# A change to a kernel

A Trainium2 kernel in raw Bass. Each change is traced through the code before it is run; then its result is given, and at the end why.

## The inputs

From the reference program:

~~~python
kernel_name = 'mk_adaln_ffn_d1_seqx_r4_36aad2'
~~~

The reference program's inputs, by name, type and shape:

~~~text
x: float32 [32, 64, 512]
itok_B_1_198: int32 [32]
L0_cond_weights: float32 [200, 64, 64]
L0_ffn_gate_W_packed: int32 [4096, 256]
L0_ffn_gate_scales: float32 [4096, 16]
L0_ffn_up_W_packed: int32 [4096, 256]
L0_ffn_up_scales: float32 [4096, 16]
L0_ffn_down_W_packed: int32 [512, 2048]
L0_ffn_down_scales: float32 [512, 128]
~~~

## The kernel

This version passes the check below. Parts that the changes do not touch are left out, as marked.

~~~python
from contextlib import ExitStack
import concourse.bass as bass
from concourse import mybir
F32 = mybir.dt.float32
F16 = mybir.dt.float16
I32 = mybir.dt.int32
U16 = mybir.dt.uint16
U32 = mybir.dt.uint32
ALU = mybir.AluOpType
ACT = mybir.ActivationFunctionType
AX = mybir.AxisListType
P = 128
G = 4
R = 32
N = 512
LO_UP = 2.0 ** 11
H_EXP = 12
W_EXP = 10
# ... lines 19 to 24 stand in the diff
GATE, UP, DOWN = range(3)
A11, A12, A22, S1, S2, S3, S4 = range(7)
FIRST21, FIRST22 = A22, S1
B11, B21, B22, T4, T1, T2, T3, B12 = range(8)
FACTORS = {1: (A11, B11), 2: (A12, B21), 3: (S4, B22), 4: (A22, T4), 5: (S1, T1), 6: (S2, T2), 7: (S3, T3)}
X, V, Z = range(3)
BANK_OF = {1: V, 6: V, 7: V, 4: V, 2: X, 5: Z, 3: Z}
OPENS = (1, 2, 5)
C22, C11, C21, C12 = range(4)
# ... lines 34 to 43 stand in the diff
FIRST_PRODUCT = {key: n for n, key in enumerate(k for k in FIRST_ORDER if type(k) is tuple)}
SUM = {key: n for n, key in enumerate((q, kind) for q in (C11, C22, C12) for kind in (GATE, UP))}
COPY = {key: n for n, key in enumerate((p, kind) for p in (1, 6, 7) for kind in (GATE, UP))}
KEPT_AT = {1: 0, 6: 1, 7: 2}
QUAD_AT = {C11: 0, C12: 1, C22: 2}
QUAD = {key: n for n, key in enumerate((C11, C22, C21, C12))}
# ... lines 50 to 56 stand in the diff
    SAMPLES, _, D = cond_w.shape
    MLP = gate_q.shape[0]
    TOK = B * D
    TT = TOK // P
    KC = H // P
# ... lines 62 to 64 left out
    SCALES = MLP * H // R // P
# ... lines 66 to 68 left out
    with ctx:
        def sb(name, shape, dt):
            return ctx.enter_context(nc.sbuf_tensor(name, shape, dt))
        def sem(name):
            return ctx.enter_context(nc.semaphore(name))
        acc = sb("acc", [P, TT, H], F32)
        hidden = sb("hidden", [P, 2, OPERANDS, 2, 2, N], F16)
# ... lines 76 to 82 left out
        shifted = sb("shifted", [P, 2, N], I32)
        codes = sb("codes", [P, 2, N], U16)
        w_row = sb("w_row", [P, 2, N], F32)
        w_col = sb("w_col", [P, 4, N], F32)
        w_sum = sb("w_sum", [P, 4, 2, P], F32)
# ... lines 88 to 104 stand in the diff
        inter_unit = sb("inter_unit", [P, 2], F32)
# ... lines 106 to 112 stand in the diff
        held = sb("held", [P, B], I32)
        chan = sb("chan", [P, TT], I32)
        row = sb("row", [P, TT], U32)
        bank = ctx.enter_context(nc.psum_tensor("bank", [P, 8, N], F32))
        all_scales = hidden[:, 1].rearrange("p o s k t -> p (o s k t)")[:, 0:2 * 3 * (SCALES + 1)].bitcast(
            F32).rearrange("p (k s) -> p k s", k=3)
        mix = split[:, 0, 1].rearrange("p q t -> p (q t)").bitcast(F32).rearrange("p (t d) -> p t d", d=D)
# ... lines 120 to 132 stand in the diff
        who_first_loaded = sem("who_first_loaded")
        who_first_held = sem("who_first_held")
        who_loaded = sem("who_loaded")
# ... lines 136 to 164 stand in the diff
        h_lo_done = [sem(f"h_lo_done{j}") for j in range(2)]
        mix_gathered = [sem(f"mix_gathered{k}") for k in range(TT)]
        mix_loaded = [sem(f"mix_loaded{k}") for k in range(4)]
# ... lines 168 to 209 left out
        def raw_of(j, which):
            s, t = {B11: (0, 0), B12: (0, 1), B21: (1, 0), B22: (1, 1)}[which]
            return raw[j][:, 2 * s:2 * s + 2, t * N:(t + 1) * N]
# ... lines 213 to 216 left out
        def operand_half(j, lo, which):
            if which == B12:
                return spare[(2 if j else 0) if not lo else (0 if j else 1)]
            return hidden[:, j, which, lo]
        def load_x(engine, k):
            tiles = slice(k * 2, k * 2 + 2)
            engine.dma_start(acc[:, tiles, :], x_tok[tiles].rearrange("t p h -> p t h")).then_inc(x_loaded[k], 16)
        def load_packed(engine, i, kind):
            words, scale = ((gate_q, gate_s), (up_q, up_s), (down_q, down_s))[kind]
            run = 2 if kind == DOWN else KC
            for g in range(G):
                to = slice(g * R, (g + 1) * R)
                if kind == DOWN:
                    w_from = words[:, i * (2 * G * HP) + g * 2 * HP:i * (2 * G * HP) + (g + 1) * 2 * HP]
                    s_from = scale[:, i * (2 * G) + g * 2:i * (2 * G) + (g + 1) * 2]
                else:
                    w_from = words[i * 2 * P:(i + 1) * 2 * P, g * KC * HP:(g + 1) * KC * HP]
                    s_from = scale[i * 2 * P:(i + 1) * 2 * P, g * KC:(g + 1) * KC]
                engine.dma_start(packed[to, kind, :].rearrange("r (b w) -> r b w", w=run * HP),
                                 w_from.rearrange("(b r) w -> r b w", r=R)).then_inc(packed_loaded[kind], 16)
                engine.dma_start(scales[to, kind, :].rearrange("r (b k) -> r b k", k=run),
                                 s_from.rearrange("(b r) k -> r b k", r=R)).then_inc(packed_loaded[kind], 16)
        def load_mix(sequencer, engine, b):
            tile, side = b // 2, b % 2
# ... lines 241 to 247 stand in the diff
            sp.dma_start(who_first[:, :], itok.rearrange("(o b) -> o b", o=1)).then_inc(who_first_loaded, 16)
            def load(i, kind):
                if i:
# ... lines 251 to 267 stand in the diff
                    load(i, kind)
            for t in range(TT):
                sp.wait_ge(acc_done, TILES * (UNITS - 2) + t + 1)
                sp.dma_start(out_tok[t], acc[:, t, :]).then_inc(stored, 16)
            sp.wait_ge(stored, 16 * TT)
        @block.gpsimd
        def _(pool):
# ... lines 275 to 285 left out
            def scale(i, kind, c):
# ... lines 287 to 295 left out
            def sums(i, kind):
                a1, a2 = (col(i, kind, c).rearrange("p (a k r) -> p k a r", k=KC, r=R) for c in range(2))
                s = [w_sum[:, n].rearrange("p k (a r) -> p k a r", r=R) for n in range(4)]
                done = 4 * (2 * (i - 1) + kind)
# ... lines 300 to 309 left out
            def weights_lo(i, kind):
# ... lines 311 to 326 left out
                nc.gpsimd.tensor_tensor(lo[:, S1:S4 + 1], w_sum[:, :], hi[:, S1:S4 + 1],
                                        ALU.subtract).then_inc(w_lo_done, 1)
                nc.gpsimd.tensor_tensor(
                    lo[:, A22].rearrange("p k (a r) -> p k a r", r=R), a2[:, 2:4],
                    hi[:, A22].rearrange("p k (a r) -> p k a r", r=R), ALU.subtract).then_inc(w_lo_done, 1)
            def down_lo(i, c):
                pool.wait_ge(w_hi_done, half(i, DOWN, c + 1))
                nc.gpsimd.tensor_tensor(
# ... lines 335 to 337 left out
                    ALU.subtract).then_inc(w_lo_done, 1)
            def hidden_lo(j, which):
                pool.wait_ge(h_hi_done[j], operand(which))
                if j and which == B12:
                    pool.wait_ge(product_done, products_before(1))
# ... lines 343 to 349 stand in the diff
            for u in range(UNITS):
                i = u // 2 + 1
                if u == 0:
                    scale(0, DOWN, 0)
                    scale(0, DOWN, 1)
# ... lines 355 to 394 left out
        @block.scalar
        def _(act):
            act.dma_start(who[:, :], itok.rearrange("(o b) -> o b", o=1).to_broadcast([P, B])
# ... lines 398 to 422 stand in the diff
                    act.wait_ge(w_sum_done, 4 * (2 * (i - 1) + kind) + 4)
                    nc.scalar.activation(hi[:, S1:S4 + 1], w_sum[:, :], ACT.Copy).then_inc(w_hi_done, 1)
                    return
                act.wait_ge(w_col_done, piece(i, kind, stage - 1) + 1)
                if i >= 2:
                    act.wait_ge(product_done, products_before(2 * (i - 1)))
                a = col(i, kind, stage - 1).rearrange("p (a k r) -> p k a r", k=KC, r=R)
                if stage == 1 or i == 0:
                    first_block = A11 if stage == 1 else FIRST21
                    nc.scalar.activation(hi[:, first_block:first_block + 2].rearrange("p o k (a r) -> p (o k) a r", r=R), a,
                                         ACT.Copy).then_inc(w_hi_done, 1)
                else:
                    nc.scalar.activation(hi[:, A22].rearrange("p k (a r) -> p k a r", r=R), a[:, 2:4],
                                         ACT.Copy).then_inc(w_hi_done, 1)
            def down_hi(i, c):
                act.wait_ge(w_col_done, piece(i, DOWN, c) + 1)
                if i >= 2:
                    act.wait_ge(tile_done, TILES * 2 * (i - 1))
                to = (slice(None), i % 2, 0, slice(None), slice(c * 256, (c + 1) * 256))
# ... lines 442 to 445 left out
                nc.scalar.activation(w_down[:, i % 2, 2, :, c * 256:(c + 1) * 256], w_down[to], ACT.Copy,
                                     scale=1.0 / LO_UP).then_inc(w_small_done, 1)
            def keep_product(u, n, kind):
# ... lines 449 to 453 left out
                if n == 7:
                    act.wait_ge(inter_lo_done if kind == GATE else inter_done, quad(u - 1, C22))
                nc.scalar.activation(part[:, kind, KEPT_AT[n], :], product_bank(kind, n), ACT.Copy).then_inc(kept_done, 1)
            def gelu(u, q):
                unit = gate_unit[:, u % 2:u % 2 + 1]
                if u < 2 or q == C21:
                    act.wait_ge(product_done, product(u, GATE, 4 if u >= 2 else q))
                    if u:
                        act.wait_ge(inter_lo_done, quad(u - 1, q))
                    to = first[:, :] if q == C21 else part[:, GATE, QUAD_AT[q], :]
                    nc.scalar.activation(to, quad_bank(GATE, q), ACT.Gelu_apprx_tanh, scale=unit).then_inc(gelu_done, 1)
                    return
                act.wait_ge(sum_done, summed(u, q, GATE))
                nc.scalar.activation(part[:, GATE, QUAD_AT[q], :], part[:, GATE, QUAD_AT[q], :], ACT.Gelu_apprx_tanh,
                                     scale=unit).then_inc(gelu_done, 1)
            def inter_hi(u, q):
                act.wait_ge(inter_done, quad(u, q))
                if u >= 2:
                    act.wait_ge(tile_done, TILES * (u - 1))
                source = first[:, :] if q == C21 else part[:, GATE, QUAD_AT[q], :]
# ... lines 474 to 523 stand in the diff
            weights_hi(1, GATE, 2)
            gelu(0, C22)
            hidden_hi(0, T1)
            hidden_hi(0, T2)
            inter_hi(0, C12)
            hidden_hi(0, T3)
            hidden_hi(0, T4)
# ... lines 531 to 538 stand in the diff
            weights_hi(1, UP, 1)
            inter_hi(1, C21)
            weights_hi(1, UP, 2)
            gelu(1, C12)
            weights_hi(1, UP, 3)
# ... lines 544 to 591 left out
        def _(dve):
            dve.wait_ge(who_first_loaded, 16)
            nc.vector.tensor_scalar(held_first[:, :], who_first[:, :], 0.0, float(SAMPLES - 1), ALU.max,
                                    ALU.min).then_inc(who_first_held, 1)
# ... lines 596 to 599 left out
            dve.wait_ge(chan_made, 2)
            for b in range(2):
                side = slice(b * C, (b + 1) * C)
# ... lines 603 to 609 stand in the diff
            def shift(i, kind, t):
                dve.wait_ge(packed_loaded[kind], (i + 1) * (16 * LOADS))
                if i or kind:
                    dve.wait_ge(codes_done, 3 * i + kind)
                source = packed[:, kind, :]
                if kind != DOWN:
                    source = source.rearrange("p (a c w) -> p c a w", a=G, c=2)
                    to = shifted[:, t, :].rearrange("p (c a w) -> p c a w", a=G, c=2)
                else:
                    to = shifted[:, t, :]
# ... lines 620 to 628 left out
            def scale_units(i, kind):
                source = scales[:, kind, :]
                if kind != DOWN:
                    source = source.rearrange("p (a c k) -> p c a k", a=G, c=2)
                    to = scale_now[:, kind, :].rearrange("p (c a k) -> p c a k", a=G, c=2)
                else:
                    to = scale_now[:, kind, :]
                nc.vector.tensor_scalar(to, source, w_factor[:, kind:kind + 1], None, ALU.mult).then_inc(scale_done, 1)
            def scale(i, kind, c):
                dve.wait_ge(codes_done, 3 * i + kind + 1)
                dve.wait_ge(scale_done, 3 * i + kind + 1)
                nc.vector.tensor_tensor(
# ... lines 641 to 643 left out
                    ALU.mult).then_inc(w_row_done, 1)
            def turn(i, kind, c):
# ... lines 646 to 651 left out
                elif i:
                    dve.wait_ge(w_lo_done, half(i - 1, UP, last_stage(i - 1)))
                if kind == DOWN:
                    source, to = w_row[:, c, :], w_col[:, n % 4, :]
                else:
# ... lines 657 to 684 stand in the diff
                nc.vector.tensor_scalar(h_square[:, one], h_top[:, one], h_top[:, one],
                                        2.0 ** -(INTER_EXP + DOWN_EXP), ALU.mult, ALU.mult).then_inc(h_square_done, 1)
                dve.wait_ge(h_factor_done, j + 1)
                nc.vector.scalar_tensor_tensor(
                    inter_unit[:, one], h_factor[:, one],
                    LO_UP * 2.0 ** (INTER_EXP - 2 * (H_EXP + W_EXP) - CODE_EXP), w_factor[:, 0:1], ALU.mult, ALU.mult)
                dve.wait_ge(h_square_done, j + 1)
                nc.vector.tensor_tensor(down_unit[:, one], h_square[:, one], w_product[:, :],
                                        ALU.mult).then_inc(units_ready, 1)
            def differences(j, both):
# ... lines 695 to 701 stand in the diff
                    nc.vector.tensor_tensor(t2, b22, t1, ALU.subtract).then_inc(t_done[j], 1)
# ... lines 703 to 715 stand in the diff
                dve.wait_ge(kept_done, copied(u, copy, kind))
                whole = part[:, kind, QUAD_AT[q], :]
                nc.vector.tensor_tensor(whole, product_bank(kind, n), whole, ALU.add).then_inc(sum_done, 1)
            def inter(u, q):
                dve.wait_ge(gelu_done, quad(u, q))
                unit = inter_unit[:, u % 2:u % 2 + 1]
                gate = first[:, :] if q == C21 else part[:, GATE, QUAD_AT[q], :]
                if u < 2 or q == C21:
                    dve.wait_ge(product_done, product(u, UP, 4 if u >= 2 else q))
                    up = quad_bank(UP, q)
                else:
                    dve.wait_ge(sum_done, summed(u, q, UP))
                    up = part[:, UP, QUAD_AT[q], :]
                nc.vector.scalar_tensor_tensor(gate, gate, unit, up, ALU.mult, ALU.mult).then_inc(inter_done, 1)
            def inter_lo(u, q):
                dve.wait_ge(inter_hi_done, quad(u, q))
                source = first[:, :] if q == C21 else part[:, GATE, QUAD_AT[q], :]
                nc.vector.scalar_tensor_tensor(split[:, 1, u % 2, q, :], split[:, 0, u % 2, q, :], -LO_UP, source,
                                               ALU.mult, ALU.add).then_inc(inter_lo_done, 1)
            def add_down(u, k):
                dve.wait_ge(tile_done, TILES * u + k + 1)
# ... lines 737 to 801 stand in the diff
            hidden_lo(1, B21)
            inter_lo(0, C21)
            turn(1, GATE, 0)
            turn(1, GATE, 1)
# ... lines 806 to 841 left out
            for u in range(2, UNITS):
# ... lines 843 to 895 left out
                if more and not even:
                    turn(i, DOWN, 1)
                add_down(u - 1, 7)
                inter_lo(u, C12)
            for k in range(TILES):
# ... lines 901 to 924 stand in the diff
            def thrice(ps, terms, opens):
                for n, (a_hi, a_lo, b_hi, b_lo, b_hi_for_lo) in enumerate(terms):
                    nc.tensor.matmul(ps, a_hi, b_hi, start=(opens and n == 0), stop=False, skip_group_check=True)
                    nc.tensor.matmul(ps, a_hi, b_lo, start=False, stop=False, skip_group_check=True)
                    made = nc.tensor.matmul(ps, a_lo, b_hi_for_lo, start=False, stop=(n == len(terms) - 1),
                                            skip_group_check=True)
                return made
            def multiply(u, kind, n):
                i, j = u // 2, u % 2
                a, b = FACTORS[n]
                if n == 1:
                    pe.wait_ge(gelu_done if kind == GATE else inter_done, quad(u - 1, C21))
                elif n in (2, 5) and u == 2:
                    pe.wait_ge(gelu_done if kind == GATE else inter_done, quad(1, C22 if n == 2 else C12))
                elif n in (2, 5):
                    pe.wait_ge(sum_done, summed(u - 1, C11 if n == 2 else C12, kind))
                elif n in (6, 7, 4):
                    pe.wait_ge(kept_done, copied(u, {6: 1, 7: 6, 4: 7}[n], kind))
                else:
                    pe.wait_ge(sum_done, summed(u, C22, kind))
# ... lines 945 to 948 left out
                thrice(product_bank(kind, n),
                       [(w_hi[:, i % 2, kind, a, kc], w_lo[:, i % 2, kind, a, kc],
                         hidden[:, j, b, 0, kc], hidden[:, j, b, 1, kc], hidden[:, j, b, 0, kc])
# ... lines 952 to 958 stand in the diff
                if j == 0:
                    pe.wait_ge(w_lo_done, half(0, kind, 1 if q in (C11, C12) else 2))
                for a, b in TERMS[q]:
                    if b in (B11, B21):
                        pe.wait_ge(h_early_lo_done[j], 1 if b == B11 else 2)
                    else:
                        pe.wait_ge(h_lo_done[j], LATE[b] + 1)
                thrice(quad_bank(kind, q),
                       [(w_hi[:, 0, kind, a, kc], w_lo[:, 0, kind, a, kc], operand_half(j, 0, b)[:, kc],
                         operand_half(j, 1, b)[:, kc], operand_half(j, 0, b)[:, kc])
                        for a, b in TERMS[q] for kc in range(2)], True).then_inc(product_done, 1)
            def down(u, k):
# ... lines 971 to 974 left out
                quads = (C11, C21) if k < 4 else (C12, C22)
                if k % 4 == 0:
# ... lines 977 to 983 stand in the diff
                thrice(down_bank(k),
                       [(split[:, 0, u % 2, q, tokens], split[:, 1, u % 2, q, tokens],
# ... lines 986 to 1027 stand in the diff
                else:
                    down(0, what)
            for u in range(2, UNITS):
                for what in UNIT_ORDER:
# ... lines 1032 to 1048 left out
        args.append(nc.dram_tensor(name, a.shape, mybir.dt.from_np(a.dtype), kind="ExternalInput").ap())
# ... lines 1050 to 1052 left out
~~~

## The check

Each version is built for the chip and then run in the instruction-level simulator with its race detector on. The run must end, and the outputs must be finite and agree with the reference within bounds. A version can fail by a data race, a semaphore race, a deadlock, NaN or inf, wrong values, a read of memory that it has not written, or a refusal by the build. The simulator fills memory that was never written with NaN and refuses most reads of bytes that still belong to an earlier tile.

## Change 1, to the kernel above

~~~diff
--- before.py
+++ after.py
@@ -19,6 +19,7 @@
 DOWN_EXP = 12
 INTER_EXP = -13
 LEAST = 2.0 ** -60
+LEAST_FACTOR = 2.0 ** -40
 EXP_BITS = 0x7F800000
 CODE_MASK = 0x8E00
 CODE_EXP = 14
@@ -34,10 +35,11 @@
 QUAD_BANK = {C11: X, C21: V, C12: Z, C22: X}
 TERMS = {C11: ((A11, B11), (A12, B21)), C21: ((FIRST21, B11), (FIRST22, B21)),
          C12: ((A11, B12), (A12, B22)), C22: ((FIRST21, B12), (FIRST22, B22))}
+BOUND = 2.0 * 64.0
 UNIT_ORDER = ((GATE, 1), (UP, 1), 0, (GATE, 2), (UP, 2), 1, (GATE, 6), (UP, 6), 2, (GATE, 7), (UP, 7), 3,
               (GATE, 5), (UP, 5), 4, (GATE, 4), (UP, 4), 5, (GATE, 3), (UP, 3), 6, 7)
-FIRST_ORDER = ((GATE, C11), "last tiles", (GATE, C21), "turn", (UP, C11), "spread", (UP, C21), (GATE, C12),
-               (GATE, C22), (UP, C12), (UP, C22))
+FIRST_ORDER = ("tiles 0", (GATE, C11), (GATE, C21), "tiles 1", "tiles 2", "turn", (UP, C11), "spread", (UP, C21),
+               "tiles 3", (GATE, C12), (GATE, C22), (UP, C12), (UP, C22))
 SECOND_ORDER = (0, 1, (GATE, C11), (GATE, C21), 2, (UP, C11), 3, (UP, C21), 4, (GATE, C12), 5, (GATE, C22), 6,
                 (UP, C12), 7, (UP, C22))
 PRODUCT = {key: n for n, key in enumerate(k for k in UNIT_ORDER if type(k) is tuple)}
@@ -50,7 +52,7 @@
 FIRST_QUAD = {key: n for n, key in enumerate((C11, C21, C12, C22))}
 SPLIT = {key: n for n, key in enumerate((B11, B21, B12, B22, T1, T2, T3, T4))}
 LATE = {key: n for n, key in enumerate((B12, B22, T1, T2, T3, T4))}
-H_ORDER = (4, 5, 0, 1, 6, 7, 2, 3)
+H_BANKS = (((0, 1), (2, 3), (4, 5), (6, 7)), ((2, 3), (6, 7), (2, 5), (6, 7)))
 DIRECT, PRODUCTS, SUMS, QUADS, TILES, OPERANDS = 8, 14, 6, 4, 8, 7
 def build(nc, x, itok, cond_w, gate_q, gate_s, up_q, up_s, down_q, down_s, out):
     B, C, H = x.shape
@@ -88,17 +90,16 @@
         part = sb("part", [P, 2, 3, N], F32)
         first = sb("first", [P, N], F32)
         h_full = sb("h_full", [P, KC, 2 * N], F32)
-        w_max = sb("w_max", [P, 3], F32)
-        w_top = sb("w_top", [P, 3], F32)
+        most = sb("most", [P, 7], F32)
+        top = sb("top", [P, 7], F32)
         w_factor = sb("w_factor", [P, 3], F32)
-        h_max = sb("h_max", [P, 2, TILES // 2 + 1], F32)
-        h_most = sb("h_most", [P, 2], F32)
+        x_max = sb("x_max", [P, 2, TILES // 2 + 1], F32)
+        mix_max = sb("mix_max", [P, 2, 2], F32)
         behind = sb("behind", [P, P], I32)
         identity = sb("identity", [P, P], F32)
-        ones = sb("ones", [3, P], F32)
-        w_largest = sb("w_largest", [3, 1], F32)
-        w_diagonal = sb("w_diagonal", [3, 3], F32)
-        h_largest = sb("h_largest", [1, 2], F32)
+        ones = sb("ones", [5, P], F32)
+        largest = sb("largest", [5, 2], F32)
+        diagonal = sb("diagonal", [5, 2, 5], F32)
         h_top = sb("h_top", [P, 2], F32)
         h_factor = sb("h_factor", [P, 2], F32)
         gate_unit = sb("gate_unit", [P, 2], F32)
@@ -106,7 +107,7 @@
         down_unit = sb("down_unit", [P, 2], F32)
         h_square = sb("h_square", [P, 2], F32)
         w_product = sb("w_product", [P, 1], F32)
-        warm = sb("warm", [3, P], F32)
+        warm = sb("warm", [5, P], F32)
         who_first = sb("who_first", [1, B], I32)
         held_first = sb("held_first", [1, B], I32)
         who = sb("who", [P, B], I32)
@@ -120,13 +121,14 @@
         raw = [h_full, hidden[:, 1, T4:].rearrange("p o s k t -> p (o s k t)").bitcast(F32).rearrange(
             "p (k t) -> p k t", k=KC)]
         spare = [part[:, UP, n, :].bitcast(F16).rearrange("p (k t) -> p k t", k=2) for n in range(3)]
-        rows_ps, all_ps = bank[:, 7, 0:P], bank[:, 7, P:P + 3]
+        rows_ps, all_ps = bank[:, 7, 0:P], bank[:, 7, P:P + 5]
+        w_top = top[:, 0:3]
         def product_bank(kind, n):
             return bank[:, kind * 3 + BANK_OF[n], :]
         def quad_bank(kind, q):
             return bank[:, kind * 3 + QUAD_BANK[q], :]
-        def half_bank(n, b):
-            return bank[:, 2 * n + b, :].rearrange("p (k i d) -> p k i d", k=KC, i=2)
+        def half_bank(j, n, b):
+            return bank[:, H_BANKS[j][n][b], :].rearrange("p (k i d) -> p k i d", k=KC, i=2)
         def down_bank(k):
             return bank[:, 6 + k % 2, :]
         x_loaded = [sem(f"x_loaded{k}") for k in range(TT // 2)]
@@ -136,29 +138,27 @@
         chan_made = sem("chan_made")
         who_held = sem("who_held")
         row_made = sem("row_made")
-        scales_loaded = sem("scales_loaded")
+        scales_loaded = [sem(f"scales_loaded{k}") for k in range(3)]
         least_set = sem("least_set")
         w_max_done = sem("w_max_done")
+        x_max_done = sem("x_max_done")
+        mix_max_done = sem("mix_max_done")
+        bound_done = sem("bound_done")
         behind_made = sem("behind_made")
         identity_made = sem("identity_made")
-        w_max_turned = sem("w_max_turned")
-        w_largest_done = sem("w_largest_done")
-        w_diagonal_done = sem("w_diagonal_done")
-        w_top_done = sem("w_top_done")
-        w_power_done = sem("w_power_done")
+        most_turned = sem("most_turned")
+        largest_done = sem("largest_done")
+        diagonal_done = sem("diagonal_done")
+        top_spread = sem("top_spread")
+        power_done = sem("power_done")
         w_factor_done = sem("w_factor_done")
         h_ready = sem("h_ready")
         h_full_done = sem("h_full_done")
-        h_max_done = sem("h_max_done")
-        h_most_done = sem("h_most_done")
-        h_most_turned = sem("h_most_turned")
-        h_largest_done = sem("h_largest_done")
         h_top_done = sem("h_top_done")
-        h_power_done = sem("h_power_done")
         h_factor_done = sem("h_factor_done")
         h_square_done = sem("h_square_done")
         units_ready = sem("units_ready")
-        h_scaled_done = [sem(f"h_scaled_done{j}") for j in range(2)]
+        h_scaled_done = sem("h_scaled_done")
         t_done = [sem(f"t_done{j}") for j in range(2)]
         h_hi_done = [sem(f"h_hi_done{j}") for j in range(2)]
         h_early_lo_done = [sem(f"h_early_lo_done{j}") for j in range(2)]
@@ -241,7 +241,7 @@
             sample = sequencer.value_load(held_first[0:1, b:b + 1], min_val=0, max_val=SAMPLES - 1)
             engine.dma_start(mix[side * C:(side + 1) * C, tile, :],
                              cond_w[bass.ds(sample, 1)].rearrange("o c d -> (o c) d")
-                             ).then_inc(mix_loaded[tile - 4], 16)
+                             ).then_inc(mix_loaded[tile], 16)
         block = ctx.enter_context(nc.Block())
         @block.sync
         def _(sp):
@@ -251,17 +251,24 @@
                     sp.wait_ge(shift_done, 6 * (i - 1) + 2 * kind + 2)
                     sp.wait_ge(scale_done, 3 * (i - 1) + kind + 1)
                 load_packed(nc.sync, i, kind)
-            for k in (2, 0, 3, 1):
+            def load_scales(kind):
+                sp.dma_start(all_scales[:, kind, 0:SCALES],
+                             (gate_s, up_s, down_s)[kind].rearrange("(p n) k -> p (n k)", p=P)
+                             ).then_inc(scales_loaded[kind], 16)
+            load_x(nc.sync, 0)
+            load_scales(GATE)
+            sp.wait_ge(who_first_held, 1)
+            for b in (0, 1):
+                load_mix(sp, nc.sync, b)
+            for k in (1, 2, 3):
                 load_x(nc.sync, k)
-            for kind, scale in enumerate((gate_s, up_s, down_s)):
-                sp.dma_start(all_scales[:, kind, 0:SCALES],
-                             scale.rearrange("(p n) k -> p (n k)", p=P)).then_inc(scales_loaded, 16)
+            load_scales(UP)
+            load_scales(DOWN)
+            load_packed(nc.sync, 0, GATE)
             load_x(nc.sync, 4)
-            load_x(nc.sync, 5)
-            load_packed(nc.sync, 0, GATE)
-            load_x(nc.sync, 6)
             load_packed(nc.sync, 0, UP)
-            load_x(nc.sync, 7)
+            for k in (5, 6, 7):
+                load_x(nc.sync, k)
             load_packed(nc.sync, 0, DOWN)
             for i in range(1, PAIRS):
                 for kind in (GATE, UP, DOWN):
@@ -343,7 +350,7 @@
                 nc.gpsimd.tensor_tensor(operand_half(j, 1, which), scaled_of(j, which), operand_half(j, 0, which),
                                         ALU.subtract).then_inc(h_lo_done[j], 1)
             pool.wait_ge(row_made, 2)
-            for t in (0, 1, 2, 3) + tuple(range(TILES, TT)):
+            for t in range(4, TT):
                 gather(t, mix_gathered[t])
             weights_lo(0, GATE)
             weights_lo(0, UP)
@@ -398,25 +405,32 @@
                           ).then_inc(who_loaded, 16)
             def keep_half(j, n, b):
                 act.wait_ge(h_ready, TILES * j + 2 * n + b + 1)
-                t = 2 * n if j else H_ORDER[2 * n]
-                nc.scalar.activation(
-                    raw[j][:, :, t * P:(t + 2) * P].rearrange("p k (i b d) -> p k i b d", i=2, b=2)[:, :, :, b],
-                    half_bank(n, b), ACT.Copy).then_inc(h_full_done, 1)
+                to = raw[j][:, :, 2 * n * P:2 * (n + 1) * P].rearrange("p k (i b d) -> p k i b d", i=2, b=2)[:, :, :, b]
+                if j:
+                    nc.scalar.activation(to, half_bank(j, n, b), ACT.Copy).then_inc(h_full_done, 1)
+                else:
+                    nc.scalar.activation(to, half_bank(j, n, b), ACT.Copy,
+                                         scale=h_factor[:, 0:1]).then_inc(h_full_done, 1)
             def hidden_hi(j, which):
-                if which in (B11, B21):
+                if j and which in (B11, B21):
+                    act.wait_ge(h_full_done, TILES + 4)
                     nc.scalar.activation(operand_half(j, 0, which), raw_of(j, which), ACT.Copy,
                                          scale=h_factor[:, j:j + 1]).then_inc(h_hi_done[j], 1)
                     return
-                if which in (B12, B22):
-                    act.wait_ge(h_scaled_done[j], 1 if which == B12 else 2)
+                if j and which in (B12, B22):
+                    act.wait_ge(h_scaled_done, 1 if which == B12 else 2)
+                elif which in (B11, B21, B12, B22):
+                    act.wait_ge(h_full_done, TILES // 2 if which in (B11, B21) else TILES)
                 else:
                     act.wait_ge(t_done[j], 4 if j else {T1: 1, T2: 2, T3: 3, T4: 4}[which])
                 nc.scalar.activation(operand_half(j, 0, which), scaled_of(j, which), ACT.Copy).then_inc(h_hi_done[j], 1)
-            def rescale(j, which):
+            def rescale(which):
                 if which in (B11, B21):
-                    act.wait_ge(h_early_lo_done[j], 1 if which == B11 else 2)
-                nc.scalar.activation(raw_of(j, which), raw_of(j, which), ACT.Copy,
-                                     scale=h_factor[:, j:j + 1]).then_inc(h_scaled_done[j], 1)
+                    act.wait_ge(h_early_lo_done[1], 1 if which == B11 else 2)
+                else:
+                    act.wait_ge(h_full_done, 2 * TILES)
+                nc.scalar.activation(raw_of(1, which), raw_of(1, which), ACT.Copy,
+                                     scale=h_factor[:, 1:2]).then_inc(h_scaled_done, 1)
             def weights_hi(i, kind, stage):
                 hi = w_hi[:, i % 2, kind]
                 if stage == 3:
@@ -474,50 +488,47 @@
                 nc.scalar.activation(split[:, 0, u % 2, q, :], source, ACT.Copy,
                                      scale=1.0 / LO_UP).then_inc(inter_hi_done, 1)
             act.wait_ge(who_first_held, 1)
-            for b in range(8, 16):
+            for b in range(2, 8):
                 load_mix(act, nc.scalar, b)
             act.wait_ge(identity_made, 1)
             nc.scalar.activation(warm[:, :], ones[:, :], ACT.Gelu_apprx_tanh)
+            act.wait_ge(h_factor_done, 1)
             keep_half(0, 0, 0)
             keep_half(0, 0, 1)
             keep_half(0, 1, 0)
             keep_half(0, 1, 1)
+            hidden_hi(0, B11)
+            hidden_hi(0, B21)
             weights_hi(0, GATE, 1)
             keep_half(0, 2, 0)
             keep_half(0, 2, 1)
-            weights_hi(0, GATE, 2)
             keep_half(0, 3, 0)
             keep_half(0, 3, 1)
+            weights_hi(0, GATE, 2)
             keep_half(1, 0, 0)
             keep_half(1, 0, 1)
+            act.wait_ge(units_ready, 1)
+            gelu(0, C11)
             weights_hi(0, UP, 1)
-            act.wait_ge(h_factor_done, 1)
-            hidden_hi(0, B11)
-            hidden_hi(0, B21)
+            gelu(0, C21)
+            weights_hi(0, UP, 2)
+            hidden_hi(0, B12)
+            hidden_hi(0, B22)
             keep_half(1, 1, 0)
             keep_half(1, 1, 1)
-            weights_hi(0, UP, 2)
-            for which in (B12, B22):
-                rescale(0, which)
-                hidden_hi(0, which)
             keep_half(1, 2, 0)
             keep_half(1, 2, 1)
-            act.wait_ge(units_ready, 1)
-            gelu(0, C11)
-            keep_half(1, 3, 0)
-            keep_half(1, 3, 1)
-            rescale(0, B11)
             down_hi(0, 0)
             down_hi(0, 1)
-            gelu(0, C21)
             inter_hi(0, C11)
             act.wait_ge(h_factor_done, 2)
             hidden_hi(1, B11)
             hidden_hi(1, B21)
-            rescale(0, B21)
             inter_hi(0, C21)
+            keep_half(1, 3, 0)
+            keep_half(1, 3, 1)
             for which in (B12, B22):
-                rescale(1, which)
+                rescale(which)
                 hidden_hi(1, which)
             gelu(0, C12)
             weights_hi(1, GATE, 1)
@@ -531,8 +542,8 @@
             inter_hi(0, C22)
             act.wait_ge(units_ready, 2)
             gelu(1, C11)
-            rescale(1, B11)
-            rescale(1, B21)
+            rescale(B11)
+            rescale(B21)
             weights_hi(1, GATE, 3)
             gelu(1, C21)
             inter_hi(1, C11)
@@ -603,7 +614,8 @@
                 nc.vector.scalar_tensor_tensor(row[side, :], held[side, :].rearrange("p (t b) -> p b t", b=2)[:, b],
                                                float(C), chan[side, :], ALU.mult, ALU.add).then_inc(row_made, 1)
             nc.vector.memset(all_scales[:, :, SCALES:], LEAST).then_inc(least_set, 1)
-            nc.vector.memset(h_max[:, :, TILES // 2:], LEAST).then_inc(least_set, 1)
+            nc.vector.memset(x_max[:, :, TILES // 2:], LEAST_FACTOR).then_inc(least_set, 1)
+            nc.vector.memset(mix_max[:, :, 1:], LEAST_FACTOR).then_inc(least_set, 1)
             nc.vector.memset(ones[:, :], 1.0).then_inc(identity_made, 1)
             dve.wait_ge(behind_made, 1)
             nc.vector.tensor_scalar(identity[:, :], behind[:, :], 0.0, None, ALU.is_equal).then_inc(identity_made, 1)
@@ -657,28 +669,50 @@
                     source = w_row[:, c, :].rearrange("p (a r k) -> p a k r", k=KC, r=R)
                     to = w_col[:, n % 4, :].rearrange("p (a k r) -> p a k r", k=KC, r=R)
                 nc.vector.transpose(to, source).then_inc(w_col_done, 1)
-            def largest_h(j, k):
-                dve.wait_ge(h_full_done, TILES * j + 2 * k + 2)
-                t = 2 * k if j else H_ORDER[2 * k]
-                nc.vector.tensor_reduce(h_max[:, j, k:k + 1], raw[j][:, :, t * P:(t + 2) * P],
-                                        AX.XY, ALU.max, apply_absolute_value=True).then_inc(h_max_done, 1)
-            def most_h(j):
-                dve.wait_ge(h_max_done, TILES // 2 * (j + 1))
-                nc.vector.tensor_reduce(h_most[:, j:j + 1], h_max[:, j, :], AX.X, ALU.max).then_inc(h_most_done, 1)
-            def h_across(j):
-                dve.wait_ge(h_most_turned, j + 1)
-                nc.vector.tensor_reduce(h_largest[:, j:j + 1], rows_ps[0:1], AX.X, ALU.max).then_inc(h_largest_done, 1)
-            def power(top, n, done, count):
-                nc.vector.tensor_scalar(top.bitcast(I32), all_ps[:, 0:n].bitcast(I32), EXP_BITS, None,
-                                        ALU.bitwise_and).then_inc(done, 1)
-                dve.wait_ge(done, count)
+            def largest_scale(kind):
+                dve.wait_ge(scales_loaded[kind], 16)
+                nc.vector.tensor_reduce(most[:, kind:kind + 1], all_scales[:, kind, :], AX.X, ALU.max,
+                                        apply_absolute_value=True).then_inc(w_max_done, 1)
+            def largest_x(j, k):
+                dve.wait_ge(x_loaded[TILES // 2 * j + k], 16)
+                tiles = slice(TILES * j + 2 * k, TILES * j + 2 * k + 2)
+                nc.vector.tensor_reduce(x_max[:, j, k:k + 1], acc[:, tiles, :], AX.XY, ALU.max,
+                                        apply_absolute_value=True).then_inc(x_max_done, 1)
+            def largest_mix(j):
+                for t in range(TILES * j, TILES * (j + 1)):
+                    if t < 4:
+                        dve.wait_ge(mix_loaded[t], 16 * 2)
+                    else:
+                        dve.wait_ge(mix_gathered[t], 16)
+                nc.vector.tensor_reduce(mix_max[:, j, 0:1], mix[:, TILES * j:TILES * (j + 1), :], AX.XY, ALU.max,
+                                        apply_absolute_value=True).then_inc(mix_max_done, 1)
+            def bounds(j):
+                to = 3 + 2 * j
+                dve.wait_ge(x_max_done, TILES // 2 * (j + 1))
+                nc.vector.tensor_reduce(most[:, to:to + 1], x_max[:, j, :], AX.X, ALU.max).then_inc(bound_done, 1)
+                dve.wait_ge(mix_max_done, j + 1)
+                nc.vector.tensor_reduce(most[:, to + 1:to + 2], mix_max[:, j, :], AX.X, ALU.max).then_inc(bound_done, 1)
+            def across(j):
+                n = 2 if j else 5
+                dve.wait_ge(most_turned, j + 1)
+                nc.vector.tensor_reduce(largest[0:n, j:j + 1], rows_ps[0:n], AX.X, ALU.max).then_inc(largest_done, 1)
+                dve.wait_ge(largest_done, j + 1)
+                nc.vector.tensor_scalar(diagonal[0:n, j, 0:n], identity[0:n, 0:n], largest[0:n, j:j + 1], None,
+                                        ALU.mult).then_inc(diagonal_done, 1)
+            def power(j):
+                n = 2 if j else 5
+                dve.wait_ge(top_spread, j + 1)
+                nc.vector.tensor_scalar(top[:, 5 * j:5 * j + n].bitcast(I32), all_ps[:, 0:n].bitcast(I32), EXP_BITS, None,
+                                        ALU.bitwise_and).then_inc(power_done, 1)
+                dve.wait_ge(power_done, j + 1)
             def inverse(to, top, exp, done):
                 nc.vector.tensor_scalar(to.bitcast(I32), top.bitcast(I32), -1.0,
                                         float((254 + exp) << 23), ALU.mult, ALU.add).then_inc(done, 1)
             def h_units(j):
-                one = slice(j, j + 1)
+                one, of = slice(j, j + 1), 3 + 2 * j
+                nc.vector.tensor_scalar(h_top[:, one], top[:, of:of + 1], top[:, of + 1:of + 2], BOUND,
+                                        ALU.mult, ALU.mult).then_inc(h_top_done, 1)
                 dve.wait_ge(h_top_done, j + 1)
-                power(h_top[:, one], 1, h_power_done, j + 1)
                 inverse(h_factor[:, one], h_top[:, one], H_EXP, h_factor_done)
                 nc.vector.tensor_scalar(gate_unit[:, one], h_top[:, one], w_top[:, 0:1], 2.0 ** -(H_EXP + W_EXP),
                                         ALU.mult, ALU.mult)
@@ -695,7 +729,8 @@
                 b11, b12, b21, b22 = (raw_of(j, which) for which in (B11, B12, B21, B22))
                 t1, t2, t3, t4 = (difference(which) for which in (T1, T2, T3, T4))
                 if both == (T1, T2):
-                    dve.wait_ge(h_scaled_done[j], 3)
+                    if j:
+                        dve.wait_ge(h_scaled_done, 3)
                     dve.wait_ge(h_lo_done[0], 6 if j else LATE[B22] + 1)
                     nc.vector.tensor_tensor(t1, b12, b11, ALU.subtract).then_inc(t_done[j], 1)
                     dve.wait_ge(t_done[j], 1)
@@ -703,13 +738,18 @@
                     return
                 dve.wait_ge(t_done[j], 2)
                 nc.vector.tensor_tensor(t3, t2, b11, ALU.subtract).then_inc(t_done[j], 1)
-                dve.wait_ge(h_scaled_done[j], 4)
+                if j:
+                    dve.wait_ge(h_scaled_done, 4)
                 nc.vector.tensor_tensor(t4, b21, t2, ALU.subtract).then_inc(t_done[j], 1)
             def hidden_lo(j, which):
                 dve.wait_ge(h_hi_done[j], operand(which))
-                nc.vector.scalar_tensor_tensor(
-                    operand_half(j, 1, which), raw_of(j, which), h_factor[:, j:j + 1], operand_half(j, 0, which),
-                    ALU.mult, ALU.subtract).then_inc(h_early_lo_done[j], 1)
+                if j:
+                    nc.vector.scalar_tensor_tensor(
+                        operand_half(j, 1, which), raw_of(j, which), h_factor[:, j:j + 1], operand_half(j, 0, which),
+                        ALU.mult, ALU.subtract).then_inc(h_early_lo_done[j], 1)
+                else:
+                    nc.vector.tensor_tensor(operand_half(j, 1, which), raw_of(j, which), operand_half(j, 0, which),
+                                            ALU.subtract).then_inc(h_early_lo_done[j], 1)
             def sum_of(u, q, kind):
                 n, copy = {C11: (2, 1), C22: (5, 7), C12: (3, 6)}[q]
                 dve.wait_ge(product_done, product(u, kind, n))
@@ -737,65 +777,60 @@
                 tile = acc[:, u % 2 * TILES + k, :]
                 nc.vector.scalar_tensor_tensor(tile, down_bank(k), down_unit[:, u % 2:u % 2 + 1], tile,
                                                ALU.mult, ALU.add).then_inc(acc_done, 1)
-            dve.wait_ge(scales_loaded, 16 * 3)
-            dve.wait_ge(least_set, 2)
-            nc.vector.tensor_reduce(w_max[:, :], all_scales, AX.X, ALU.max,
-                                    apply_absolute_value=True).then_inc(w_max_done, 1)
-            largest_h(0, 0)
-            dve.wait_ge(w_max_turned, 1)
-            nc.vector.tensor_reduce(w_largest[:, :], rows_ps[0:3], AX.X, ALU.max).then_inc(w_largest_done, 1)
-            dve.wait_ge(w_largest_done, 1)
-            nc.vector.tensor_scalar(w_diagonal[:, :], identity[0:3, 0:3], w_largest[:, :], None,
-                                    ALU.mult).then_inc(w_diagonal_done, 1)
+            dve.wait_ge(least_set, 3)
+            largest_x(0, 0)
+            largest_scale(GATE)
+            largest_x(0, 1)
+            largest_x(0, 2)
+            largest_x(0, 3)
+            largest_scale(UP)
+            largest_scale(DOWN)
+            largest_mix(0)
+            bounds(0)
+            across(0)
             shift(0, GATE, 0)
             shift(0, GATE, 1)
             mask(0, GATE)
-            dve.wait_ge(w_top_done, 1)
-            power(w_top[:, :], 3, w_power_done, 1)
+            power(0)
             for kind, exp in ((GATE, W_EXP), (UP, W_EXP), (DOWN, DOWN_EXP)):
                 inverse(w_factor[:, kind:kind + 1], w_top[:, kind:kind + 1], exp + CODE_EXP, w_factor_done)
             nc.vector.tensor_scalar(w_product[:, :], w_top[:, 0:1], w_top[:, 1:2], w_top[:, 2:3],
                                     ALU.mult, ALU.mult)
             dve.wait_ge(w_factor_done, 3)
+            h_units(0)
             scale_units(0, GATE)
             scale(0, GATE, 0)
             turn(0, GATE, 0)
-            largest_h(0, 1)
             scale(0, GATE, 1)
             turn(0, GATE, 1)
-            largest_h(0, 2)
+            hidden_lo(0, B11)
+            hidden_lo(0, B21)
             shift(0, UP, 0)
             shift(0, UP, 1)
-            largest_h(0, 3)
-            most_h(0)
             mask(0, UP)
             scale_units(0, UP)
-            h_across(0)
             scale(0, UP, 0)
             turn(0, UP, 0)
             scale(0, UP, 1)
-            h_units(0)
             turn(0, UP, 1)
-            hidden_lo(0, B11)
-            hidden_lo(0, B21)
-            largest_h(1, 0)
+            for k in range(TILES // 2):
+                largest_x(1, k)
+            largest_mix(1)
+            bounds(1)
             shift(0, DOWN, 0)
             shift(0, DOWN, 1)
             mask(0, DOWN)
             scale_units(0, DOWN)
-            largest_h(1, 1)
+            across(1)
             shift(1, GATE, 0)
             shift(1, GATE, 1)
-            largest_h(1, 2)
             turn(0, DOWN, 0)
+            inter(0, C11)
+            power(1)
+            h_units(1)
             turn(0, DOWN, 1)
             mask(1, GATE)
             scale_units(1, GATE)
-            largest_h(1, 3)
-            most_h(1)
-            h_across(1)
-            inter(0, C11)
-            h_units(1)
             inter_lo(0, C11)
             hidden_lo(1, B11)
             inter(0, C21)
@@ -901,24 +936,33 @@
                 add_down(UNITS - 1, k)
         @block.tensor
         def _(pe):
-            def turn_max(maxima, n, made, count, turned):
-                pe.wait_ge(made, count)
-                nc.tensor.matmul(rows_ps[0:n], maxima, identity[:, :], start=True, stop=True).then_inc(turned, 1)
-            def spread(top, n, made, count, done):
-                pe.wait_ge(made, count)
-                nc.tensor.matmul(all_ps[:, 0:n], ones[0:n, :], top, start=True, stop=True).then_inc(done, 1)
+            def turn_most(j):
+                n = 2 if j else 5
+                pe.wait_ge(bound_done, 2 * (j + 1))
+                pe.wait_ge(w_max_done, 3)
+                if j:
+                    pe.wait_ge(h_full_done, TILES + 4)
+                nc.tensor.matmul(rows_ps[0:n], most[:, 5 * j:5 * j + n], identity[:, :],
+                                 start=True, stop=True).then_inc(most_turned, 1)
+            def spread(j):
+                n = 2 if j else 5
+                pe.wait_ge(diagonal_done, j + 1)
+                nc.tensor.matmul(all_ps[:, 0:n], ones[0:n, :], diagonal[0:n, j, 0:n],
+                                 start=True, stop=True).then_inc(top_spread, 1)
             def hidden_tile(j, n, t, i):
                 for kc in range(KC):
                     for b in range(2):
                         side, tile = slice(b * C, (b + 1) * C), j * TILES + t + i
                         made = nc.tensor.matmul(
-                            half_bank(n, b)[:, kc, i],
+                            half_bank(j, n, b)[:, kc, i],
                             acc[side, tile, :].rearrange("p (m k) -> p k m", k=KC)[:, kc],
                             mix[side, tile, :], start=True, stop=True)
                         if kc == KC - 1 and i == 1:
                             made.then_inc(h_ready, 1)
             def second_tile(n, i):
-                pe.wait_ge(h_full_done, 2 * n + 2)
+                pe.wait_ge(h_full_done, (4, TILES, TILES + 2, TILES + 4)[n])
+                if n == 3:
+                    pe.wait_ge(power_done, 2)
                 pe.wait_ge(x_loaded[TILES // 2 + n], 16)
                 pe.wait_ge(mix_gathered[TILES + 2 * n + i], 16)
                 hidden_tile(1, n, 2 * n, i)
@@ -952,7 +996,8 @@
                         for kc in range(2)], n in OPENS).then_inc(product_done, 1)
             def multiply_first(j, kind, q):
                 if j == 0 and q != C22:
-                    pe.wait_ge(h_full_done, TILES + kind * 3 + QUAD_BANK[q] + 1)
+                    pe.wait_ge(h_full_done, {(GATE, C11): 2, (GATE, C21): 2, (UP, C11): TILES + 2, (UP, C21): TILES,
+                                             (GATE, C12): TILES + 6, (UP, C12): TILES + 6}[kind, q])
                 else:
                     pe.wait_ge(gelu_done if kind == GATE else inter_done,
                                quad(j, C11) if q == C22 else quad(0, C22 if q == C11 else q))
@@ -977,7 +1022,8 @@
                     for q in quads:
                         pe.wait_ge(inter_lo_done, quad(u, q))
                 if u == 0 and k < 2:
-                    pe.wait_ge(h_power_done, 2)
+                    pe.wait_ge(power_done, 2)
+                    pe.wait_ge(h_full_done, 2 * TILES)
                 if TILES * u + k >= 2:
                     pe.wait_ge(acc_done, TILES * u + k - 1)
                 tokens = slice(k % 4 * P, (k % 4 + 1) * P)
@@ -986,42 +1032,29 @@
                          w_down[:, i % 2, 0, c], w_down[:, i % 2, 1, c], w_down[:, i % 2, 2, c])
                         for c, q in enumerate(quads)], True).then_inc(tile_done, 1)
             pe.wait_ge(identity_made, 2)
-            for n in range(TILES // 2):
-                for i in range(2):
-                    t = H_ORDER[2 * n] + i
-                    if n == 1 and i == 1:
-                        turn_max(w_max[:, :], 3, w_max_done, 1, w_max_turned)
-                    if n == 2 and i == 0:
-                        spread(w_diagonal[:, :], 3, w_diagonal_done, 1, w_top_done)
-                    pe.wait_ge(x_loaded[t // 2], 16)
-                    if t < 4:
-                        pe.wait_ge(mix_gathered[t], 16)
-                    else:
-                        pe.wait_ge(mix_loaded[t - 4], 16 * 2)
-                    if n == 3:
-                        pe.wait_ge(w_power_done, 1)
-                    hidden_tile(0, n, H_ORDER[2 * n], i)
-            second_tile(0, 0)
-            second_tile(0, 1)
-            pe.wait_ge(h_full_done, TILES)
-            turn_max(h_most[:, 0:1], 1, h_most_done, 1, h_most_turned)
-            second_tile(1, 0)
-            spread(h_largest[:, 0:1], 1, h_largest_done, 1, h_top_done)
-            second_tile(1, 1)
-            second_tile(2, 0)
-            second_tile(2, 1)
+            for t in range(TILES):
+                if t == 5:
+                    turn_most(0)
+                if t == 6:
+                    spread(0)
+                    pe.wait_ge(power_done, 1)
+                pe.wait_ge(x_loaded[t // 2], 16)
+                if t < 4:
+                    pe.wait_ge(mix_loaded[t], 16 * 2)
+                else:
+                    pe.wait_ge(mix_gathered[t], 16)
+                hidden_tile(0, t // 2, t // 2 * 2, t % 2)
             for what in FIRST_ORDER:
                 if type(what) is tuple:
                     multiply_first(0, *what)
                 elif what == "turn":
-                    pe.wait_ge(h_full_done, 2 * TILES)
-                    turn_max(h_most[:, 1:2], 1, h_most_done, 2, h_most_turned)
+                    turn_most(1)
                 elif what == "spread":
-                    spread(h_largest[:, 1:2], 1, h_largest_done, 2, h_top_done)
-                else:
-                    pe.wait_ge(h_power_done, 1)
-                    second_tile(3, 0)
-                    second_tile(3, 1)
+                    spread(1)
+                else:
+                    n = int(what[-1])
+                    second_tile(n, 0)
+                    second_tile(n, 1)
             for what in SECOND_ORDER:
                 if type(what) is tuple:
                     multiply_first(1, *what)
~~~

### Trace

1. Hunks, in order.
 - Constants: `LEAST_FACTOR`, `BOUND = 128`, new `FIRST_ORDER`, and `H_BANKS` in place of `H_ORDER`.
 - SBUF: `most`, `top`, `x_max`, `mix_max`, `largest`, `diagonal` replace the `w_*`/`h_*` maxima. `ones` and `warm` get 5 rows.
 - PSUM: `all_ps` is 5 columns of bank 7, and `half_bank` goes through `H_BANKS`.
 - Semaphores: three `scales_loaded`, one `h_scaled_done`, and new ones for maxima and turns.
 - SP: a new load order; it loads mix b 0,1. ACT loads b 2..7, Pool gathers t 4..15.
 - ACT: `keep_half(0)` scales by `h_factor`; `rescale` remains for j=1 only; new order.
 - DVE: bounds come from x and mix instead of h. `hidden_lo(0)` is a plain subtract.
 - PE: turn/spread are merged, with new waits in `second_tile`, `multiply_first` and `down`.

2. Who fills each mix tile? b 0..7 gives `tile = b // 2` = 0..3, two DMAs each on `mix_loaded[tile]`; readers wait `16 * 2`, the full count. Tiles 4..15 are covered by `mix_gathered[t]` at 16. SP and ACT both wait `who_first_held` before `value_load`; SP issues the load that DVE needs before that wait, so no circle forms. Every tile has a writer.

3. Are the maxima written before being read? `least_set` 3 covers the three LEAST columns. `most` columns 0..2 come from `largest_scale`, 3,4 from `bounds(0)`, 5,6 from `bounds(1)` (`to = 3 + 2 * j`). `turn_most(0)` reads 0:5 after `bound_done` 2 and `w_max_done` 3; `turn_most(1)` reads 5:7 after `bound_done` 4. `power` writes `top` 0:5, then 5:7; `h_units` reads 3,4, then 5,6. `x_max` is waited at 4 and 8, `mix_max` at 1 and 2. All columns line up.

4. Identity is read in `across` with no direct wait. PE waits `identity_made` 2 before `turn_most`, whose `most_turned` DVE awaits, so the order is transitive.

5. ACT's `h_full_done` sequence: tiles j=0 n=0,1 give 1..4, n=2 gives 5,6, n=3 gives 7,8; j=1 n=0 gives 9,10, n=1 11,12, n=2 13,14, n=3 15,16.
 - `second_tile` 0 (banks 2,3) waits 4: `keep_half(0,1,*)` has read them.
 - n=1 (6,7) waits 8: read by `keep_half(0,3,*)`.
 - n=2 (2,5) waits 10: bank 2 was released at 9, bank 5 at 6.
 - n=3 (6,7) waits 12 plus `power_done` 2, which frees bank 7 of `all_ps`.
 Each reuse is released.

6. The quad banks: GATE C11/C21/C12 are 0/1/2, UP are 3/4/5.
 - C11 and C21 of GATE wait 2, so banks 0,1 are read.
 - UP C11, bank 3, waits 10, after `keep_half(1,0,1)`.
 - UP C21, bank 4, waits 8; bank 4 was released at 5.
 - GATE C12, bank 2, and UP C12, bank 5, wait 14, after `keep_half(1,2,*)`.
 - C22 waits for the C11 consumer of its bank.
 No PSUM overlap appears. The two sides b of a tile use distinct banks; the Trainium skill says that different row tiles cannot access the same PSUM bank at the same time.

7. Bank 7 in the first group. `turn_most(0)` at t=5 writes it while tiles go to 4,5; `spread(0)` at t=6 waits `diagonal_done` 1, after DVE has read `rows_ps`; tile n=3 starts after `power_done` 1. For j=1, `turn_most(1)` waits 12, after `keep_half(1,1,1)` read bank 7; `spread(1)` waits `diagonal_done` 2. `down` waits `power_done` 2 and 16. Every engine change has a semaphore.

8. Could the new orders deadlock? At the start, PE tiles 0..4 need only DMA, DVE reaches `across(0)` from DMA alone, and ACT waits `h_factor_done` 1, which needs `power(0)` after `spread(0)`; PE's t=6 waits only DVE. ACT then keeps 1..8, PE does "tiles 0", ACT keeps 9,10.
 In the middle: ACT `gelu(0, C11)` needs PE GATE C11, which precedes "tiles 1" and needs `weights_lo` from Pool, hence `weights_hi(0, GATE, 2)`, earlier on ACT. ACT's `weights_hi(0, UP, 2)` needs DVE `turn(0, UP, 1)`, before `across(1)`. Then ACT reaches 12 and PE "turn" goes. DVE `across(1)` passes; `inter(0, C11)` needs UP C11, which needs 10 and Pool's UP low halves; `power(1)` needs "spread", right after UP C11.
 Last: `down_hi(0, 1)` needs `turn(0, DOWN, 1)`, after `h_units(1)`, which needs none of ACT's later work. `inter_hi(0, C21)` precedes `keep_half(1,3,*)` and needs UP C21, which PE does before "tiles 3". GATE C12 needs 14, already given. Pool lines 355 to 394 are left out and unchanged. No cycle in the printed lines.

9. Product numbering: the order of tuples in `FIRST_ORDER` is still GATE C11, GATE C21, UP C11, UP C21, then C12/C22 as before, so `FIRST_PRODUCT` matches issue. Gelu and inter orders begin C11, C21 as `FIRST_QUAD` does.

10. Scaled halves. `raw_of(0, B11)` and B21 are tokens 0..511, kept by n=0,1, wait 4; B12/B22 wait 8. For j=1, B11/B21 wait 12, and `rescale(B12)` waits 16. The `rescale` order B12, B22, B11, B21 gives 1..4; `differences` waits 3 for T1/T2 and 4 for T4. For j=0, `differences` waits `h_lo_done[0]`, which lies behind `hidden_hi(0, B22)` and so behind 8. Ordered.

11. Is `w_product` safe, being now written just before `h_units(0)`? Its write has no increment, but the `h_square_done` wait comes from a later instruction on the strict FIFO VectorE, so `down_unit` reads after completion. The overlay `all_scales` on `hidden[:, 1]` is overwritten by `hidden_hi(1, B11)` only after `h_factor_done` 2, long after `w_max_done`.

12. Range: with 64 terms, |h| < 64·(2·x_top)(2·mix_top) = 2·h_top, as h_top holds 128·x_top·mix_top. The scaled h stays under 2^13; a four-fold T stays under 2^15, within fp16. No inf.

13. Does the looser bound cost precision? For random data h_top may exceed the former by about 2^5 to 2^6. `h` still has two fp16 parts, leaving a tiny error. The intermediate shrinks by the square, perhaps 2^12, and its high half may reach fp16 subnormals; `inter_lo` keeps the residual scaled by `LO_UP` 2^11, leaving perhaps 1e-5 relative error. The bound of the check is not printed, so some risk stays.

14. Operands: `tensor_tensor` fp32 minus fp16 to fp16 has the shape Pool already uses; ACT's scale is a `[P, 1]` pointer; matmuls with K=5 or 2 start at partition 0. Legal.

15. Weighing: no race, cycle or unwritten read was found. The riskiest new access is `second_tile(3)` and `turn_most(1)` in bank 7, closed by `pe.wait_ge(power_done, 2)` and `pe.wait_ge(h_full_done, TILES + 4)`. The residual doubt is precision of the intermediate. The forecast is a pass.

Verdict before the run: it passes the check (chance of passing: 77 in 100).

### Result

The version passed the check.

## Why change 1 passed

A near version failed with a data race:

~~~text
RaceCondition: Single-core race (core 0)
READ(hidden) without proper synchronization with prior op WRITE(hidden) which is Activation instruction #41, but this READ is only synchronized with Activation instructions through #38.
Prior Instruction I-1712 : ACT Activation wait:S[h_ready]>=15 out=[dt.float32@hidden_set+11008:[[14336, 128], [1024, 4], [128, 2], [1, 64]]] in=[dt.float32@bank_set+3072:[[4096, 128], [1, 512]], 0, 1, 0] func=ActivationFunctionType.Copy  update:S[h_full_done]++1
[cut]
~~~

From that version to this one:

~~~diff
--- before.py
+++ after.py
@@ -414,4 +414,5 @@
             def hidden_hi(j, which):
                 if j and which in (B11, B21):
+                    act.wait_ge(h_full_done, TILES + 4)
                     nc.scalar.activation(operand_half(j, 0, which), raw_of(j, which), ACT.Copy,
                                          scale=h_factor[:, j:j + 1]).then_inc(h_hi_done[j], 1)
@@ -427,4 +428,6 @@
                 if which in (B11, B21):
                     act.wait_ge(h_early_lo_done[1], 1 if which == B11 else 2)
+                else:
+                    act.wait_ge(h_full_done, 2 * TILES)
                 nc.scalar.activation(raw_of(1, which), raw_of(1, which), ACT.Copy,
                                      scale=h_factor[:, 1:2]).then_inc(h_scaled_done, 1)
@@ -959,6 +962,4 @@
             def second_tile(n, i):
                 pe.wait_ge(h_full_done, (4, TILES, TILES + 2, TILES + 4)[n])
-                if n == 2:
-                    pe.wait_ge(h_full_done, TILES + 2)
                 if n == 3:
                     pe.wait_ge(power_done, 2)
~~~

The easiest place to break is `rescale(B12)` for j=1. It reads tokens 512 to 1023 of `raw[1]`, which `keep_half(1, 2, *)` and `keep_half(1, 3, *)` write on the same engine. Before the change `h_factor_done` 2 covered this: `largest_h(1, 3)` waited `h_full_done` 8+6+2 = 16, and `h_units(1)` followed from it. Now the factor comes from x and mix, so it no longer implies those writes; through `turn_most(1)` it implies only 12. The added `act.wait_ge(h_full_done, 2 * TILES)` restores 16. `rescale(B22)` takes the same branch.

The near version lacks that line. Its message names a prior Activation with `S[h_ready]>=15`: 8+2·3+0+1, so `keep_half(1, 3, 0)`. It wrote `hidden` from bank 6: the b = 0 half of tokens 768 to 1023, 64 of every 128. The message cuts off the reader, but the repair fixes it. This write is `h_full_done` 15; the wait added in `hidden_hi` asks only 12, the wait dropped from `second_tile` repeated 10, and only the `rescale` branch asks 16. `rescale(B12)`, the first call to take that branch, has no other wait on that write. `keep_half(1, 3, 1)` has the same exposure.

The deciding rule fits the message: a write and a later read need a wait or an explicit drain between them even on one engine. The Trainium skill's VectorE page agrees in kind, measuring stale same-engine reads, one with a ScalarE accumulator output. The simulator pass says nothing about chip timing.

The trace in hindsight. The forecast was right. Step 10 decided it: "B11/B21 wait 12, and `rescale(B12)` waits 16" names the ordering the near version lacked, which is the 16; the 12 it already had through `turn_most(1)`. Step 15 ranked bank 7 above it, though its cited waits hold.

Step 8 is false in "PE tiles 0..4 need only DMA": PE first waits `identity_made` 2 from DVE, and tile 4 needs a gather Pool issues after `row_made` 2. "DVE reaches `across(0)` from DMA alone" is false too: DVE waits `chan_made` and `behind_made`, and `largest_mix(0)` waits the gathers of tiles 4 to 7, which Pool issues. "PE's t=6 waits only DVE" leaves out `x_loaded[3]` and `mix_gathered[6]`. The step also asks too much for GATE C11: its printed wait is `half(0, kind, 1)`, the first weight half, and it is C21 that waits for stage 2. None of these makes a cycle.

Step 8 rested on left-out Pool lines and step 13 on a guessed precision loss; the pass settles both for these inputs in the simulator.

To carry over. When a scale factor stops being computed from the data it scales, list the earlier writes that its semaphore used to imply, including writes by the same engine, and check that each later read has its own wait for them.
